# A change to a kernel

A Trainium2 kernel in raw Bass. Each change is traced through the code before it is run; then its result is given, and at the end why.

## The inputs

From the reference program:

~~~python
kernel_name = 'mk_macaron_d1_jaxref_r8_aafb87'
_drawn_inputs = setup_inputs
def setup_inputs(seed: int=0):
    np.random.seed(seed)
    _w = jnp.asarray
    def _L0_attn_setup():
        import jax, jax.numpy as jnp
        import numpy as np
        B, T, V = (4, 512, 128)
        DECAY_INIT = 3.0
        key = jax.random.key(seed)
        k_x, = jax.random.split(key, 1)
        x = jax.random.normal(k_x, (B, T, V), dtype=jnp.float32)
        return {'x': x, 'decay_logit': jnp.asarray(DECAY_INIT, dtype=jnp.float32), 'out_scale': jnp.asarray(0.1, dtype=jnp.float32), 'q_scale': jnp.ones((V,), dtype=jnp.float32), 'k_scale': jnp.ones((V,), dtype=jnp.float32)}
    _L0_attn_in = _L0_attn_setup()
    def _L0_ffn_setup():
        import jax, jax.numpy as jnp
        import numpy as np
        B, S, H, D, E = (4, 128, 128, 512, 8)
        key = jax.random.key(seed)
        ks = jax.random.split(key, 12)
        def init(k, shape, fan_in):
            return jax.random.normal(k, shape, jnp.float32) / np.float32(np.sqrt(fan_in))
        return {'x': jax.random.normal(ks[0], (B, S, H), jnp.float32), 'Wq': init(ks[1], (H, H), H), 'bq': jnp.zeros((H,), jnp.float32), 'Wk': init(ks[2], (H, H), H), 'bk': jnp.zeros((H,), jnp.float32), 'Wv': init(ks[3], (H, H), H), 'bv': jnp.zeros((H,), jnp.float32), 'Wo': init(ks[4], (H, H), H), 'bo': jnp.zeros((H,), jnp.float32), 'Wg': init(ks[5], (H, E), H), 'bg': jnp.zeros((E,), jnp.float32), 'W1': init(ks[6], (E, H, D), H), 'b1': jnp.zeros((E, D), jnp.float32), 'W2': init(ks[7], (E, D, H), D), 'b2': jnp.zeros((E, H), jnp.float32)}
    _L0_ffn_in = _L0_ffn_setup()
    _d = {'L0_attn_x': _L0_attn_in['x'], 'L0_attn_decay_logit': _L0_attn_in['decay_logit'], 'L0_attn_out_scale': _L0_attn_in['out_scale'], 'L0_attn_q_scale': _L0_attn_in['q_scale'], 'L0_attn_k_scale': _L0_attn_in['k_scale'], 'L0_ffn_Wq': _L0_ffn_in['Wq'], 'L0_ffn_bq': _L0_ffn_in['bq'], 'L0_ffn_Wk': _L0_ffn_in['Wk'], 'L0_ffn_bk': _L0_ffn_in['bk'], 'L0_ffn_Wv': _L0_ffn_in['Wv'], 'L0_ffn_bv': _L0_ffn_in['bv'], 'L0_ffn_Wo': _L0_ffn_in['Wo'], 'L0_ffn_bo': _L0_ffn_in['bo'], 'L0_ffn_Wg': _L0_ffn_in['Wg'], 'L0_ffn_bg': _L0_ffn_in['bg'], 'L0_ffn_W1': _L0_ffn_in['W1'], 'L0_ffn_b1': _L0_ffn_in['b1'], 'L0_ffn_W2': _L0_ffn_in['W2'], 'L0_ffn_b2': _L0_ffn_in['b2']}
    _x0 = _d['L0_attn_x']
    _d['L0_attn_x'] = jax.random.normal(jax.random.fold_in(jax.random.key(seed), 1), (8, 256, 128), dtype=_x0.dtype)
    del _x0
    return _d
def setup_inputs(seed=0):
    import zlib
    import numpy as np
    out = dict(_drawn_inputs(seed))
    spreads = {'L0_attn_q_scale': (1.0, 0.2),
     'L0_attn_k_scale': (1.0, 0.2),
     'L0_ffn_bq': (0.0, 0.8),
     'L0_ffn_bk': (0.0, 0.8),
     'L0_ffn_bv': (0.0, 0.1),
     'L0_ffn_bo': (0.0, 0.1),
     'L0_ffn_bg': (0.0, 0.779),
     'L0_ffn_b1': (0.0, 0.406),
     'L0_ffn_b2': (0.0, 0.278)}
    factors = {}
    for name, (base, spread) in spreads.items():
        noise = np.random.default_rng([zlib.crc32(name.encode()), seed]).standard_normal(out[name].shape)
        drawn = base * np.exp(spread * noise) if base else spread * noise
        out[name] = jnp.asarray(drawn.astype(out[name].dtype))
    for name, factor in factors.items():
        out[name] = (out[name] * factor).astype(out[name].dtype)
    return out
~~~

## The kernel

This version passes the check below. Parts that the changes do not touch are left out, as marked.

~~~python
from contextlib import ExitStack
import concourse.bass as bass
from concourse import mybir
F32 = mybir.dt.float32
F32R = mybir.dt.float32r
ALU = mybir.AluOpType
ACT = mybir.ActivationFunctionType
AX_X = mybir.AxisListType.X
P = 128
NCH = 4
CH = 512
TL = CH // P
SEQ = 256
NB = CH // SEQ
NE = 8
DQ = 4
UNITS = NE * DQ
PHASES = 2 * NCH
EPS = 1e-5
LAG = 3
NU = 2
# ... lines 22 to 30 stand in the diff
AT_AT = (13, 15)
AT_C, AT_A, AT_LG, AT_GT = 17, 19, 22, 26
AT_FOLD = 7
AT_RNORM = 8
AT_VT = 12
# ... lines 36 to 43 stand in the diff
            return ctx.enter_context(nc.sbuf_tensor(name, shape, dt))
        def bank(name):
            return ctx.enter_context(nc.psum_tensor(name, [P, 512], F32))
# ... lines 47 to 75 stand in the diff
        v = sb("v", [P, TL, P])
        st_p = sb("st_p", [P, TL, 6])
        mv_p = sb("mv_p", [P, TL, 2])
        rs_p = sb("rs_p", [P, 2, TL])
        st_r = sb("st_r", [P, TL, 6])
        mv_r = sb("mv_r", [P, TL, 2])
        rs_r = sb("rs_r", [P, 2, TL])
        uT = sb("uT", [P, CH])
        qT = sb("qT", [P, CH])
        kT = sb("kT", [P, CH])
# ... lines 86 to 90 left out
        attn = sb("attn", [P, NB, 2, SEQ])
        attnT = sb("attnT", [P, NB, 2, SEQ])
        cT = sb("cT", [P, CH])
        facc = sb("facc", [P, 2, CH])
        zhi = sb("zhi", [P, 2, CH], F32R)
        zlo = sb("zlo", [P, 2, CH], F32R)
        lg = sb("lg", [P, TL, NE])
        lmx = sb("lmx", [P, TL])
        lsh = sb("lsh", [P, TL, NE])
        lex = sb("lex", [P, TL, NE])
        lsm = sb("lsm", [P, TL])
        lrc = sb("lrc", [P, TL])
        gts = sb("gts", [P, TL, NE])
        gT = sb("gT", [NE, CH])
        gbc = sb("gbc", [P, 2, NE, CH])
        hF = sb("hF", [P, NHF, CH])
        hhi = sb("hhi", [P, NHS, CH], F32R)
        hlo = sb("hlo", [P, NHS, CH], F32R)
        gated = sb("gated", [P, 2, CH])
        rqT = sb("rqT", [P, CH])
        rkT = sb("rkT", [P, CH])
        pT = sb("pT", [P, NB, 384])
        up_ps = [bank(f"up_ps{i}") for i in range(NU)]
# ... lines 114 to 132 stand in the diff
        up_ready, relu_done = sem("up_ready"), sem("relu_done")
        hi_act_done, hi_vec_done, lo_done = sem("hi_act_done"), sem("hi_vec_done"), sem("lo_done")
        down_ready, gate_done, sum_done = sem("down_ready"), sem("gate_done"), sem("sum_done")
        p_stat, p_var, p_eps, p_rstd, p_u = (sem(f"p_{n}") for n in ("stat", "var", "eps", "rstd", "u"))
        r_stat, r_var, r_eps, r_rstd, r_v = (sem(f"r_{n}") for n in ("stat", "var", "eps", "rstd", "v"))
        uT_ready, uT_done = sem("uT_ready"), sem("uT_done")
        q_ready, q_done = sem("q_ready"), sem("q_done")
        k_ready, k_done = sem("k_ready"), sem("k_done")
        sc_ready, smx_done, nmx_done = sem("sc_ready"), sem("smx_done"), sem("nmx_done")
        exp_done, rsum_done, attn_done = sem("exp_done"), sem("rsum_done"), sem("attn_done")
        at_ready, at_done = sem("at_ready"), sem("at_done")
        c_ready, c_done = sem("c_ready"), sem("c_done")
        a_ready, z_done, zhi_done, zlo_done = sem("a_ready"), sem("z_done"), sem("zhi_done"), sem("zlo_done")
        lg_ready, lg_done, lmx_done, lsh_done = sem("lg_ready"), sem("lg_done"), sem("lmx_done"), sem("lsh_done")
        lex_done, lsm_done, lrc_done, gts_done = sem("lex_done"), sem("lsm_done"), sem("lrc_done"), sem("gts_done")
        gT_ready, gT_done = sem("gT_ready"), sem("gT_done")
        gates_out = sem("gates_out")
        gbc_in = [sem(f"gbc_in{i}") for i in range(2)]
        fold_ready, fold_done = sem("fold_ready"), sem("fold_done")
        vT_ready, rqk_done = sem("vT_ready"), sem("rqk_done")
        rsc_ready, pT_done = sem("rsc_ready"), sem("pT_done")
        r_ready, rx_done = sem("r_ready"), sem("rx_done")
        stored = sem("stored")
        per_phase = {True: HI_ON_ACT.count(True), False: HI_ON_ACT.count(False)}
        def hi_count(j, n, on_act):
            return per_phase[on_act] * j + HI_ON_ACT[:n + 1].count(on_act)
        def rows_of(chunk):
            return xs[:, bass.ds(chunk * TL, TL), :] if not isinstance(chunk, int) else \
                xs[:, chunk * TL:(chunk + 1) * TL, :]
# ... lines 162 to 185 stand in the diff
                if k >= 2:
                    sp.wait_ge(gbc_in[par], 16 * (k // 2))
                sp.dma_start(gates_dram[par], gT[:, :]).then_inc(gates_out, 16)
                sp.wait_ge(gates_out, 16 * (k + 1))
                if k >= 2:
                    sp.wait_ge(gate_done, NE * (k - 1))
                sp.dma_start(gbc[:, par, :, :], gates_dram[par:par + 1].to_broadcast([P, NE, CH])
                             ).then_inc(gbc_in[par], 16)
# ... lines 194 to 202 stand in the diff
            for j in range(PHASES):
                if j > NCH:
                    store(j - 1)
                if j + 1 < PHASES:
                    spread_gates(j + 1)
            store(PHASES - 1)
            sp.wait_ge(stored, 16 * NCH)
        @block.tensor
        def _(pe):
            def up(j, n):
# ... lines 213 to 219 stand in the diff
                    pe.wait_ge(relu_done, T - NU + 1)
# ... lines 221 to 228 stand in the diff
                if j == 0 and d == 0:
                    pe.wait_ge(wlo_done, 2 * e + 2)
# ... lines 231 to 243 stand in the diff
                    last = pe.transpose(dst[:, t * P:(t + 1) * P], src_of(t), ident)
                last.then_inc(done, 1)
            def p_uT(k):
                pe.wait_ge(p_u, k + 1)
                if k >= 1:
                    pe.wait_ge(gT_done, k)
# ... lines 250 to 259 stand in the diff
                keys = kT[:, b * SEQ:(b + 1) * SEQ]
                for i in range(2):
                    last = pe.matmul(p_ps[1 - b][:, i * SEQ:(i + 1) * SEQ],
                                     qT[:, b * SEQ + i * P:b * SEQ + (i + 1) * P], keys, start=True, stop=True)
                last.then_inc(sc_ready, 1)
            def p_attnT(k, b):
                pe.wait_ge(attn_done, NB * k + b + 1)
                for kt in range(2):
                    for i in range(2):
                        at = kt * SEQ + i * P
                        last = pe.transpose(p_ps[1 - b][:, at:at + P], attn[:, b, i, kt * P:(kt + 1) * P], ident)
                last.then_inc(at_ready, 1)
            def p_context(k):
                pe.wait_ge(at_done, NB * (k + 1))
                for b in range(NB):
                    for kt in range(2):
                        last = pe.matmul(p_ps[1][:, b * SEQ:(b + 1) * SEQ], u[:, 2 * b + kt, :],
                                         attnT[:, b, kt, :], start=(kt == 0), stop=(kt == 1))
                last.then_inc(c_ready, 1)
            def p_project(k):
                pe.wait_ge(c_done, k + 1)
                if k == 0:
                    pe.wait_ge(wvo_done, 1)
                pe.matmul(p_ps[0][:, :], wvo[:, :], cT[:, :], start=True, stop=True).then_inc(a_ready, 1)
            def p_logits(k):
# ... lines 285 to 291 stand in the diff
                for t in range(TL):
                    last = pe.transpose(p_ps[0][0:NE, t * P:(t + 1) * P], gts[:, t, :], ident)
                last.then_inc(gT_ready, 1)
            def fold(j):
                pe.wait_ge(sum_done, NE * (j + 1))
                if 1 <= j <= NCH:
                    pe.wait_ge(rx_done, j)
                elif j > NCH:
                    pe.wait_ge(fold_done, j)
                transpose_tiles(r_ps[0], lambda t: facc[:, j % 2, t * P:(t + 1) * P], fold_ready)
            def r_vT(c):
                pe.wait_ge(r_v, c + 1)
                transpose_tiles(r_ps[1], lambda t: v[:, t, :], vT_ready)
            def r_scores(c, b):
                pe.wait_ge(rqk_done, c + 1)
                o = b * SEQ
                pe.matmul(r_ps[b][:, 0:P], rkT[:, o:o + P], rqT[:, o:o + P], start=True, stop=True)
                pe.matmul(r_ps[b][:, P:P + SEQ], rkT[:, o + P:o + SEQ], rqT[:, o:o + SEQ],
                          start=True, stop=True).then_inc(rsc_ready, 1)
            def r_retrieve(c):
                pe.wait_ge(pT_done, NB * (c + 1))
                for b in range(NB):
                    t0 = r_ps[0][:, (2 * b) * P:(2 * b + 1) * P]
                    t1 = r_ps[0][:, (2 * b + 1) * P:(2 * b + 2) * P]
                    pe.matmul(t0, pT[:, b, 0:P], v[:, 2 * b, :], start=True, stop=False)
# ... lines 317 to 334 stand in the diff
            for b in range(NB):
# ... lines 336 to 344 stand in the diff
                    up(j, n)
                    if n >= LAG:
# ... lines 347 to 352 stand in the diff
                        if j <= NCH:
                            if n == AT_VT:
                                r_vT(j - 1)
                            if n in AT_RSC:
                                r_scores(j - 1, AT_RSC.index(n))
                            if n == AT_R:
                                r_retrieve(j - 1)
                    k = j + 1
                    if k < PHASES:
# ... lines 362 to 374 left out
                            p_project(k)
                        if n == AT_LG:
                            p_logits(k)
                        if n == AT_GT:
                            p_gatesT(k)
            for n in range(UNITS - LAG, UNITS):
                down(PHASES - 1, n)
# ... lines 382 to 414 stand in the diff
                    act.wait_ge(z_done, k)
# ... lines 416 to 426 stand in the diff
                if k >= 1:
                    act.wait_ge(attn_done, NB * (k - 1) + b + 1)
                for i in range(2):
                    last = act.activation(ex[:, b, i, :], p_ps[1 - b][:, i * SEQ:(i + 1) * SEQ], ACT.Exp,
                                          bias=nmx[:, b, i:i + 1], scale=SCALE, accum_out=esum[:, b, i:i + 1])
                last.then_inc(exp_done, 1)
            def p_attnT(k, b):
                act.wait_ge(at_ready, NB * k + b + 1)
                act.copy(attnT[:, b, :, :].rearrange("p a s -> p (a s)"), p_ps[1 - b][:, :]).then_inc(at_done, 1)
            def p_context(k):
                act.wait_ge(c_ready, k + 1)
                act.copy(cT[:, :], p_ps[1][:, :]).then_inc(c_done, 1)
            def p_gate_exp(k):
                act.wait_ge(lsh_done, k + 1)
                act.activation(lex[:, :, :], lsh[:, :, :], ACT.Exp).then_inc(lex_done, 1)
            def p_gatesT(k):
                act.wait_ge(gT_ready, k + 1)
                if k >= 1:
                    act.wait_ge(gates_out, 16 * k)
# ... lines 446 to 460 stand in the diff
            act.copy(wvo[:, :], down_ps[0][:, 0:P]).then_inc(wvo_done, 1)
            for b in range(NB):
                p_exp(0, b)
            for b in range(NB):
                p_attnT(0, b)
# ... lines 466 to 478 stand in the diff
                        if n == 24:
                            act.wait_ge(dcy_vec, 2)
                            act.activation(dcy[:, 3:4], dcy[:, 2:3], ACT.Exp, scale=-1.0).then_inc(dcy_act, 1)
                            act.wait_ge(dcy_act, 1)
# ... lines 483 to 489 stand in the diff
                    if k < PHASES:
                        if n == AT_UT:
                            p_uT(k)
                        if n == AT_Q:
                            p_q(k)
                        if n == AT_K:
                            p_k(k)
# ... lines 497 to 502 left out
                        if n == AT_LG:
                            p_gate_exp(k)
                        if n == AT_GT:
                            p_gatesT(k)
        @block.vector
        def _(dve):
            def hi(j, n):
                T = UNITS * j + n
                if T >= NHS:
                    dve.wait_ge(down_ready, T - NHS + 1)
                dve.wait_ge(relu_done, T + 1)
                dve.tensor_copy(hhi[:, T % NHS, :], hF[:, T % NHF, :]).then_inc(hi_vec_done, 1)
            def lo(j, n):
                T = UNITS * j + n
                if T >= NHS:
                    dve.wait_ge(down_ready, T - NHS + 1)
                dve.wait_ge(hi_act_done if HI_ON_ACT[n] else hi_vec_done, hi_count(j, n, HI_ON_ACT[n]))
                dve.tensor_tensor(hlo[:, T % NHS, :], hF[:, T % NHF, :], hhi[:, T % NHS, :].bitcast(F32),
                                  ALU.subtract).then_inc(lo_done, 1)
            def gate(j, e):
                G = NE * j + e
                dve.wait_ge(down_ready, UNITS * j + DQ * (e + 1))
                if e == 0:
                    dve.wait_ge(gbc_in[j % 2], 16 * (j // 2 + 1))
# ... lines 527 to 533 stand in the diff
                    last = dve.bn_stats(st[:, t, :], row_tile(chunk, t))
                last.then_inc(stat, 1)
                dve.wait_ge(stat, count)
                for t in range(TL):
                    last = dve.bn_aggr(mv[:, t, :], st[:, t, :])
                last.then_inc(var, 1)
                dve.wait_ge(var, count)
                dve.tensor_scalar(rs[:, 0, :], mv[:, :, 1], EPS, None, ALU.add).then_inc(eps, 1)
            def norm_apply(chunk, count, dst, mv, rs, rstd, done):
                dve.wait_ge(rstd, count)
                for t in range(TL):
                    last = dve.tensor_scalar(dst[:, t, :], row_tile(chunk, t), mv[:, t, 0:1], rs[:, 1, t:t + 1],
                                             ALU.subtract, ALU.mult)
                last.then_inc(done, 1)
            def p_norm_stats(k):
                c = k % NCH
                if k == 1:
                    dve.wait_ge(xrest_in, 16)
                if k >= NCH:
                    dve.wait_ge(rx_done, c + 1)
                norm_stats(c, k + 1, st_p, mv_p, rs_p, p_stat, p_var, p_eps)
            def p_norm(k):
                if k >= 1:
                    dve.wait_ge(c_ready, k)
                norm_apply(k % NCH, k + 1, u, mv_p, rs_p, p_rstd, p_u)
            def p_max(k, b):
                dve.wait_ge(sc_ready, NB * k + b + 1)
                dve.tensor_reduce(smx[:, b, :], p_ps[1 - b][:, :].rearrange("p (i s) -> p i s", i=2),
                                  AX_X, ALU.max).then_inc(smx_done, 1)
                dve.wait_ge(smx_done, NB * k + b + 1)
                dve.tensor_scalar(nmx[:, b, :], smx[:, b, :], -SCALE, None, ALU.mult).then_inc(nmx_done, 1)
            def p_attn(k, b):
# ... lines 566 to 568 left out
                for i in range(2):
                    last = dve.tensor_scalar(attn[:, b, i, :], ex[:, b, i, :], rsum[:, b, i:i + 1], None, ALU.mult)
                last.then_inc(attn_done, 1)
            def p_z(k):
                par = k % 2
                dve.wait_ge(a_ready, k + 1)
                if k == 0:
                    dve.wait_ge(bvo_done, 1)
                dve.scalar_tensor_tensor(out=facc[:, par, :], in0=p_ps[0][:, :], scalar=bvo[:, 0:1],
                                         in1=uT[:, :], op0=ALU.add, op1=ALU.add).then_inc(z_done, 1)
                dve.wait_ge(z_done, k + 1)
                dve.tensor_copy(zhi[:, par, :], facc[:, par, :]).then_inc(zhi_done, 1)
            def p_zlo(k):
                par = k % 2
                dve.wait_ge(zhi_done, k + 1)
                dve.tensor_tensor(zlo[:, par, :], facc[:, par, :], zhi[:, par, :].bitcast(F32),
# ... lines 585 to 594 stand in the diff
                dve.tensor_tensor(lsh[:, :, :], lg[:, :, :], lmx[:, :].unsqueeze(2).to_broadcast([P, TL, NE]),
                                  ALU.subtract).then_inc(lsh_done, 1)
            def p_gate_norm(k):
                dve.wait_ge(lex_done, k + 1)
                dve.tensor_reduce(lsm[:, :], lex[:, :, :], AX_X, ALU.add).then_inc(lsm_done, 1)
                dve.wait_ge(lsm_done, k + 1)
                dve.reciprocal(lrc[:, :], lsm[:, :]).then_inc(lrc_done, 1)
                dve.wait_ge(lrc_done, k + 1)
                dve.tensor_tensor(gts[:, :, :], lex[:, :, :], lrc[:, :].unsqueeze(2).to_broadcast([P, TL, NE]),
                                  ALU.mult).then_inc(gts_done, 1)
            def fold(j):
                dve.wait_ge(fold_ready, j + 1)
                rows = rows_of(j % NCH)
                dve.scalar_tensor_tensor(out=rows, in0=r_ps[0][:, :].rearrange("p (t h) -> p t h", t=TL),
                                         scalar=0.5, in1=rows, op0=ALU.mult, op1=ALU.add).then_inc(fold_done, 1)
# ... lines 610 to 613 left out
                norm_apply(c, c + 1, v, mv_r, rs_r, r_rstd, r_v)
            def r_decay(c, b):
                dve.wait_ge(rsc_ready, NB * c + b + 1)
                dve.wait_ge(dmask_done, 1)
                dve.tensor_tensor(pT[:, b, :], r_ps[b][:, 0:384], dmask[:, :], ALU.mult).then_inc(pT_done, 1)
            def r_add(c):
# ... lines 620 to 649 stand in the diff
                        if j <= NCH:
                            if n == AT_RNORM:
                                r_norm_stats(j - 1)
                            if n == AT_RNORM + 2:
                                r_norm(j - 1)
                            if n in AT_RSC:
# ... lines 656 to 658 left out
                    if k < PHASES:
# ... lines 660 to 671 left out
                        if n == AT_LG:
                            p_gate_shift(k)
                        if n == AT_LG + 1:
                            p_gate_norm(k)
                    if j == 0 and n == 26:
                        dve.wait_ge(dcy_act, 2)
                        dve.wait_ge(dcy_vec, 3)
# ... lines 679 to 685 stand in the diff
                    m = n - LAG - 1
                    if m >= 0 and m % DQ == DQ - 1:
                        gate(j, m // DQ)
                    elif m < 0 and (m + UNITS) % DQ == DQ - 1 and j >= 1:
                        gate(j - 1, NE - 1)
            gate(PHASES - 1, NE - 1)
            fold(PHASES - 1)
        @block.gpsimd
        def _(pool):
            def rstd(count, rs, eps, done):
                pool.wait_ge(eps, count)
# ... lines 697 to 706 stand in the diff
                pool.wait_ge(gate_done, G + 1)
                if G >= 1:
                    pool.wait_ge(sum_done, G)
                acc = facc[:, j % 2, :]
                pool.tensor_tensor(acc, acc, gated[:, e % 2, :], ALU.add).then_inc(sum_done, 1)
            pool.memset(mhalf[:, :], -0.5).then_inc(mhalf_set, 1)
# ... lines 713 to 716 left out
            for j in range(PHASES):
                if j + 1 < PHASES:
                    rstd(j + 2, rs_p, p_eps, p_rstd)
                if j >= 1:
                    add(j - 1, NE - 1)
                    if j <= NCH:
                        rstd(j, rs_r, r_eps, r_rstd)
                for e in range(NE - 1):
                    if j == 0 and e + 2 < NE:
                        split_w_lo(e + 2)
# ... lines 727 to 755 stand in the diff
~~~

## The check

Each version is built for the chip and then run in the instruction-level simulator with its race detector on. The run must end, and the outputs must be finite and agree with the reference within bounds. A version can fail by a data race, a semaphore race, a deadlock, NaN or inf, wrong values, a read of memory that it has not written, or a refusal by the build. The simulator fills memory that was never written with NaN and refuses most reads of bytes that still belong to an earlier tile. The race detector takes semaphore waits and drains, with what follows from them, as order. Queue order serves between TensorE's matmuls and transposes, except in the row-tile case below; on another engine it does not order a compute instruction's write after an earlier compute instruction's read, whatever the distance. It also counts as data races, when nothing orders them, two engines on one PSUM bank and 32-partition quadrant, reads included; two matmuls from different row tiles of one tiling mode into one bank and quadrant; and two Pool instructions in which different Q7 cores both read or both write the same 16 partitions, the cores being counted from each operand's start partition. A wait on an engine's compute instruction covers its earlier compute instructions. Most reads of SBUF or PSUM bytes last written under another tensor's name are refused, padding included.

## Change 1, to the kernel above

~~~diff
--- before.py
+++ after.py
@@ -22,9 +22,11 @@
 NWR = 4
 NHF = 4
 NHS = 4
-ROW_B1, ROW_B2 = 0, 32
-ROW_BQ, ROW_BK, ROW_BV, ROW_BO, ROW_QS, ROW_KS = range(40, 46)
-NROWS = 46
+COL_B1, COL_B2 = 0, 32
+COL_BQ, COL_BK, COL_BV, COL_BO, COL_QS, COL_KS, COL_DECAY, COL_OSCALE = range(40, 48)
+COL_BG = 48
+NCOLS = COL_BG + NE
+NATTN = 4 * P + NE
 AT_NORM = 0
 AT_UT, AT_Q, AT_K = 5, 7, 8
 AT_SC = (9, 10)
@@ -36,8 +38,7 @@
 AT_RSC = (14, 16)
 AT_R = 19
 HI_ON_ACT = [n % 2 == 0 for n in range(UNITS)]
-def macaron(nc, x, decay_logit, out_scale, q_scale, k_scale, Wq, bq, Wk, bk, Wv, bv, Wo, bo,
-            Wg, bg, W1, b1, W2, b2, shapes, gates_dram, out):
+def macaron(nc, x, experts, attn_weights, params, identity, decay_shapes, gates_dram, out):
     ctx = ExitStack()
     with ctx:
         def sb(name, shape, dt=F32):
@@ -47,29 +48,21 @@
         def sem(name):
             return ctx.enter_context(nc.semaphore(name))
         xs = sb("xs", [P, NCH * TL, P])
-        w1raw = sb("w1raw", [P, NWR, CH])
-        w2raw = sb("w2raw", [P, NWR, CH])
+        wraw = sb("wraw", [P, NWR, 2, CH])
         w1hi = sb("w1hi", [P, NE, CH], F32R)
         w1lo = sb("w1lo", [P, NE, CH], F32R)
         w2hi = sb("w2hi", [P, NE, CH], F32R)
         w2lo = sb("w2lo", [P, NE, CH], F32R)
-        wq = sb("wq", [P, P])
-        wk = sb("wk", [P, P])
-        wv = sb("wv", [P, P])
-        wo = sb("wo", [P, P])
-        wvT = sb("wvT", [P, P])
+        wattn = sb("wattn", [P, NATTN])
+        wq, wk, wvT, wo = (wattn[:, i * P:(i + 1) * P] for i in range(4))
+        wg = wattn[:, 4 * P:NATTN]
         wvo = sb("wvo", [P, P])
         bvo = sb("bvo", [P, 1])
-        wg = sb("wg", [P, NE])
-        bg_all = sb("bg_all", [P, NE])
-        prow = sb("prow", [NROWS, P])
-        pcol = sb("pcol", [P, NROWS])
-        shp = sb("shp", [P, P + 2 * 384])
-        ident = shp[:, 0:P]
-        expo = shp[:, P:P + 384]
-        causal = shp[:, P + 384:P + 768]
+        pcol = sb("pcol", [P, NCOLS])
+        ident_t = sb("ident_t", [P, P])
+        ident = ident_t[:, :]
+        shp = sb("shp", [P, 2, 384])
         dcy = sb("dcy", [P, 8])
-        oscale = sb("oscale", [P, 1])
         dmask = sb("dmask", [P, 384])
         mhalf = sb("mhalf", [P, TL])
         u = sb("u", [P, TL, P])
@@ -114,19 +107,16 @@
         down_ps = [bank(f"down_ps{i}") for i in range(2)]
         p_ps = [bank(f"p_ps{i}") for i in range(2)]
         r_ps = [bank(f"r_ps{i}") for i in range(2)]
+        x0_in = sem("x0_in")
+        ident_in = sem("ident_in")
+        wattn_in = sem("wattn_in")
+        params_in = sem("params_in")
         shapes_in = sem("shapes_in")
-        x0_in = sem("x0_in")
         xrest_in = sem("xrest_in")
-        prow_in = sem("prow_in")
-        wattn_in = sem("wattn_in")
-        bcast_in = sem("bcast_in")
-        w1_in = [sem(f"w1_in{e}") for e in range(NE)]
-        w2_in = [sem(f"w2_in{e}") for e in range(NE)]
+        w_in = [sem(f"w_in{e}") for e in range(NE)]
         mhalf_set = sem("mhalf_set")
         whi_done = sem("whi_done")
         wlo_done = sem("wlo_done")
-        pcolT_ready, pcol_done = sem("pcolT_ready"), sem("pcol_done")
-        wvT_ready, wvT_done = sem("wvT_ready"), sem("wvT_done")
         wvo_ready, wvo_done = sem("wvo_ready"), sem("wvo_done")
         bvo_ready, bvo_done = sem("bvo_ready"), sem("bvo_done")
         dcy_vec, dcy_act, dmask_done = sem("dcy_vec"), sem("dcy_act"), sem("dmask_done")
@@ -162,24 +152,16 @@
         def row_tile(chunk, t):
             return xs[:, bass.ds(chunk * TL + t, 1), :] if not isinstance(chunk, int) else \
                 xs[:, chunk * TL + t, :]
-        def dram_rows(t, chunk0, n):
-            return t.rearrange("b s h -> (b s) h").rearrange("(t p) h -> p t h", p=P)[
-                :, chunk0 * TL:(chunk0 + n) * TL, :]
         block = ctx.enter_context(nc.Block())
         @block.sync
         def _(sp):
-            sp.dma_start(rows_of(0), dram_rows(x, 0, 1)).then_inc(x0_in, 16)
-            sp.dma_start(shp[:, :], shapes).then_inc(shapes_in, 16)
-            for w, dst in ((Wq, wq), (Wk, wk), (Wv, wv), (Wo, wo), (Wg, wg)):
-                sp.dma_start(dst[:, :], w).then_inc(wattn_in, 16)
+            sp.dma_start(rows_of(0), x[:, 0:TL, :]).then_inc(x0_in, 16)
+            sp.dma_start(ident, identity).then_inc(ident_in, 16)
+            sp.dma_start(pcol[:, :], params).then_inc(params_in, 16)
             def load_expert(e):
                 if e >= NWR:
-                    sp.wait_ge(wlo_done, 2 * (e - NWR) + 1)
-                sp.dma_start(w1raw[:, e % NWR, :], W1[e]).then_inc(w1_in[e], 16)
-                if e >= NWR:
                     sp.wait_ge(wlo_done, 2 * (e - NWR) + 2)
-                sp.dma_start(w2raw[:, e % NWR, :].rearrange("p (c h) -> p c h", c=DQ),
-                             W2[e].rearrange("(c p) h -> p c h", p=P)).then_inc(w2_in[e], 16)
+                sp.dma_start(wraw[:, e % NWR, :, :], experts[:, e, :, :]).then_inc(w_in[e], 16)
             def spread_gates(k):
                 par = k % 2
                 sp.wait_ge(gT_done, k + 1)
@@ -194,9 +176,11 @@
             def store(j):
                 c = j % NCH
                 sp.wait_ge(fold_done, j + 1)
-                sp.dma_start(dram_rows(out, c, 1), rows_of(c)).then_inc(stored, 16)
+                sp.dma_start(out[:, c * TL:(c + 1) * TL, :], rows_of(c)).then_inc(stored, 16)
             for e in range(NWR):
                 load_expert(e)
+            sp.dma_start(xs[:, TL:, :], x[:, TL:, :]).then_inc(xrest_in, 16)
+            sp.dma_start(shp[:, :, :], decay_shapes).then_inc(shapes_in, 16)
             spread_gates(0)
             for e in range(NWR, NE):
                 load_expert(e)
@@ -213,7 +197,7 @@
                 e, d = divmod(n, DQ)
                 T = UNITS * j + n
                 if n == 0:
-                    pe.wait_ge(zlo_done, j + 1)
+                    pe.wait_ge(zhi_done, j + 1)
                 if j == 0 and d == 0:
                     pe.wait_ge(wlo_done, 2 * e + 1)
                 if T >= NU:
@@ -221,8 +205,10 @@
                 dst = up_ps[n % NU][:, :]
                 cols = slice(P * d, P * d + P)
                 pe.matmul(dst, w1lo[:, e, cols], zhi[:, j % 2, :], start=True, stop=False)
-                pe.matmul(dst, w1hi[:, e, cols], zlo[:, j % 2, :], start=False, stop=False)
-                pe.matmul(dst, w1hi[:, e, cols], zhi[:, j % 2, :], start=False, stop=True).then_inc(up_ready, 1)
+                pe.matmul(dst, w1hi[:, e, cols], zhi[:, j % 2, :], start=False, stop=False)
+                if n == 0:
+                    pe.wait_ge(zlo_done, j + 1)
+                pe.matmul(dst, w1hi[:, e, cols], zlo[:, j % 2, :], start=False, stop=True).then_inc(up_ready, 1)
             def down(j, n):
                 e, d = divmod(n, DQ)
                 T = UNITS * j + n
@@ -231,13 +217,14 @@
                 G = NE * j + e
                 if d == 0 and G >= 2:
                     pe.wait_ge(gate_done, G - 1)
-                pe.wait_ge(lo_done, T + 1)
+                pe.wait_ge(hi_act_done if HI_ON_ACT[n] else hi_vec_done, hi_count(j, n, HI_ON_ACT[n]))
                 dst = down_ps[e % 2][:, :]
                 cols = slice(P * d, P * d + P)
                 h = T % NHS
                 pe.matmul(dst, w2lo[:, e, cols], hhi[:, h, :], start=(d == 0), stop=False)
-                pe.matmul(dst, w2hi[:, e, cols], hlo[:, h, :], start=False, stop=False)
-                pe.matmul(dst, w2hi[:, e, cols], hhi[:, h, :], start=False, stop=(d == DQ - 1)
+                pe.matmul(dst, w2hi[:, e, cols], hhi[:, h, :], start=False, stop=False)
+                pe.wait_ge(lo_done, T + 1)
+                pe.matmul(dst, w2hi[:, e, cols], hlo[:, h, :], start=False, stop=(d == DQ - 1)
                           ).then_inc(down_ready, 1)
             def transpose_tiles(dst, src_of, done):
                 for t in range(TL):
@@ -250,10 +237,10 @@
                 transpose_tiles(p_ps[0], lambda t: u[:, t, :], uT_ready)
             def p_q(k):
                 pe.wait_ge(uT_done, k + 1)
-                pe.matmul(p_ps[1][:, :], wq[:, :], uT[:, :], start=True, stop=True).then_inc(q_ready, 1)
+                pe.matmul(p_ps[1][:, :], wq, uT[:, :], start=True, stop=True).then_inc(q_ready, 1)
             def p_k(k):
                 pe.wait_ge(uT_done, k + 1)
-                pe.matmul(p_ps[0][:, :], wk[:, :], uT[:, :], start=True, stop=True).then_inc(k_ready, 1)
+                pe.matmul(p_ps[0][:, :], wk, uT[:, :], start=True, stop=True).then_inc(k_ready, 1)
             def p_scores(k, b):
                 pe.wait_ge(q_done, k + 1)
                 pe.wait_ge(k_done, k + 1)
@@ -285,7 +272,7 @@
                 pe.wait_ge(z_done, k + 1)
                 for t in range(TL):
                     last = pe.matmul(p_ps[1][:, t * NE:(t + 1) * NE], facc[:, k % 2, t * P:(t + 1) * P],
-                                     wg[:, :], start=True, stop=True)
+                                     wg, start=True, stop=True)
                 last.then_inc(lg_ready, 1)
             def p_gatesT(k):
                 pe.wait_ge(gts_done, k + 1)
@@ -317,18 +304,14 @@
                     pe.matmul(t0, pT[:, b, P:2 * P], v[:, 2 * b + 1, :], start=False, stop=True)
                     last = pe.matmul(t1, pT[:, b, 2 * P:3 * P], v[:, 2 * b + 1, :], start=True, stop=True)
                 last.then_inc(r_ready, 1)
-            pe.wait_ge(shapes_in, 16)
+            pe.wait_ge(ident_in, 16)
             p_uT(0)
-            pe.wait_ge(wattn_in, 16 * 5)
+            pe.wait_ge(wattn_in, 16)
             p_q(0)
             p_k(0)
-            pe.wait_ge(prow_in, 16 * 8)
-            pe.transpose(up_ps[0][:, 0:NROWS], prow[:, :], ident[0:NROWS, 0:NROWS]).then_inc(pcolT_ready, 1)
-            pe.transpose(up_ps[1][:, 0:P], wv[:, :], ident).then_inc(wvT_ready, 1)
-            pe.wait_ge(wvT_done, 1)
-            pe.matmul(down_ps[0][:, 0:P], wvT[:, :], wo[:, :], start=True, stop=True).then_inc(wvo_ready, 1)
-            pe.wait_ge(pcol_done, 1)
-            pe.matmul(down_ps[1][:, 0:1], wo[:, :], pcol[:, ROW_BV:ROW_BV + 1], start=True, stop=True
+            pe.matmul(down_ps[0][:, 0:P], wvT, wo, start=True, stop=True).then_inc(wvo_ready, 1)
+            pe.wait_ge(params_in, 16)
+            pe.matmul(down_ps[1][:, 0:1], wo, pcol[:, COL_BV:COL_BV + 1], start=True, stop=True
                       ).then_inc(bvo_ready, 1)
             for b in range(NB):
                 p_scores(0, b)
@@ -336,9 +319,6 @@
                 p_attnT(0, b)
             p_context(0)
             p_project(0)
-            p_logits(0)
-            p_gatesT(0)
-            pe.wait_ge(wvo_done, 1)
             pe.wait_ge(bvo_done, 1)
             for j in range(PHASES):
                 for n in range(UNITS):
@@ -347,6 +327,10 @@
                         down(j, n - LAG)
                     elif j >= 1:
                         down(j - 1, UNITS + n - LAG)
+                    if j == 0 and n == 0:
+                        p_logits(0)
+                    if j == 0 and n == 2:
+                        p_gatesT(0)
                     if j >= 1:
                         if n == AT_FOLD:
                             fold(j - 1)
@@ -382,33 +366,25 @@
             fold(PHASES - 1)
         @block.scalar
         def _(act):
-            for row, src in ((ROW_B1, b1.rearrange("e (c d) -> (e c) d", c=DQ)), (ROW_B2, b2)):
-                act.dma_start(prow[row:row + src.shape[0], :], src).then_inc(prow_in, 16)
-            for row, src in ((ROW_BQ, bq), (ROW_BK, bk), (ROW_BV, bv), (ROW_BO, bo),
-                             (ROW_QS, q_scale), (ROW_KS, k_scale)):
-                act.dma_start(prow[row:row + 1, :], src.rearrange("(a h) -> a h", a=1)).then_inc(prow_in, 16)
-            act.dma_start(bg_all[:, :], bg.rearrange("(a e) -> a e", a=1).to_broadcast([P, NE])).then_inc(bcast_in, 16)
-            act.dma_start(dcy[:, 0:1], decay_logit.to_broadcast([P, 1])).then_inc(bcast_in, 16)
-            act.dma_start(oscale[:, :], out_scale.to_broadcast([P, 1])).then_inc(bcast_in, 16)
-            act.dma_start(xs[:, TL:, :], dram_rows(x, 1, NCH - 1)).then_inc(xrest_in, 16)
+            act.dma_start(wattn[:, :], attn_weights).then_inc(wattn_in, 16)
             def relu(j, n):
                 T = UNITS * j + n
                 act.wait_ge(up_ready, T + 1)
                 if T >= NHF:
                     act.wait_ge(lo_done, T - NHF + 1)
                 act.activation(hF[:, T % NHF, :], up_ps[n % NU][:, :], ACT.Relu,
-                               bias=pcol[:, ROW_B1 + n:ROW_B1 + n + 1]).then_inc(relu_done, 1)
+                               bias=pcol[:, COL_B1 + n:COL_B1 + n + 1]).then_inc(relu_done, 1)
             def hi(j, n):
                 T = UNITS * j + n
+                act.wait_ge(up_ready, T + 1)
                 if T >= NHS:
                     act.wait_ge(down_ready, T - NHS + 1)
-                act.wait_ge(relu_done, T + 1)
-                act.copy(hhi[:, T % NHS, :], hF[:, T % NHF, :]).then_inc(hi_act_done, 1)
+                act.activation(hhi[:, T % NHS, :], up_ps[n % NU][:, :], ACT.Relu,
+                               bias=pcol[:, COL_B1 + n:COL_B1 + n + 1]).then_inc(hi_act_done, 1)
             def split_w_hi(e):
-                act.wait_ge(w1_in[e], 16)
-                act.copy(w1hi[:, e, :], w1raw[:, e % NWR, :]).then_inc(whi_done, 1)
-                act.wait_ge(w2_in[e], 16)
-                act.copy(w2hi[:, e, :], w2raw[:, e % NWR, :]).then_inc(whi_done, 1)
+                act.wait_ge(w_in[e], 16)
+                act.copy(w1hi[:, e, :], wraw[:, e % NWR, 0, :]).then_inc(whi_done, 1)
+                act.copy(w2hi[:, e, :], wraw[:, e % NWR, 1, :]).then_inc(whi_done, 1)
             def p_uT(k):
                 act.wait_ge(uT_ready, k + 1)
                 if k >= 1:
@@ -416,11 +392,11 @@
                 act.copy(uT[:, :], p_ps[0][:, :]).then_inc(uT_done, 1)
             def p_q(k):
                 act.wait_ge(q_ready, k + 1)
-                act.activation(qT[:, :], p_ps[1][:, :], ACT.Identity, bias=pcol[:, ROW_BQ:ROW_BQ + 1]
+                act.activation(qT[:, :], p_ps[1][:, :], ACT.Identity, bias=pcol[:, COL_BQ:COL_BQ + 1]
                                ).then_inc(q_done, 1)
             def p_k(k):
                 act.wait_ge(k_ready, k + 1)
-                act.activation(kT[:, :], p_ps[0][:, :], ACT.Identity, bias=pcol[:, ROW_BK:ROW_BK + 1]
+                act.activation(kT[:, :], p_ps[0][:, :], ACT.Identity, bias=pcol[:, COL_BK:COL_BK + 1]
                                ).then_inc(k_done, 1)
             def p_exp(k, b):
                 act.wait_ge(nmx_done, NB * k + b + 1)
@@ -446,15 +422,11 @@
                 act.copy(gT[:, :], p_ps[0][0:NE, :]).then_inc(gT_done, 1)
             def r_qk(c):
                 act.wait_ge(vT_ready, c + 1)
-                act.activation(rqT[:, :], r_ps[1][:, :], ACT.Copy, scale=pcol[:, ROW_QS:ROW_QS + 1])
-                act.activation(rkT[:, :], r_ps[1][:, :], ACT.Copy, scale=pcol[:, ROW_KS:ROW_KS + 1]
+                act.activation(rqT[:, :], r_ps[1][:, :], ACT.Copy, scale=pcol[:, COL_QS:COL_QS + 1])
+                act.activation(rkT[:, :], r_ps[1][:, :], ACT.Copy, scale=pcol[:, COL_KS:COL_KS + 1]
                                ).then_inc(rqk_done, 1)
             p_uT(0)
-            act.wait_ge(pcolT_ready, 1)
-            act.copy(pcol[:, :], up_ps[0][:, 0:NROWS]).then_inc(pcol_done, 1)
-            act.wait_ge(wvT_ready, 1)
-            act.copy(wvT[:, :], up_ps[1][:, 0:P]).then_inc(wvT_done, 1)
-            act.wait_ge(pcol_done, 1)
+            act.wait_ge(params_in, 16)
             p_q(0)
             p_k(0)
             act.wait_ge(wvo_ready, 1)
@@ -466,13 +438,15 @@
             split_w_hi(0)
             p_context(0)
             split_w_hi(1)
-            p_gate_exp(0)
-            p_gatesT(0)
             for j in range(PHASES):
                 for n in range(UNITS):
-                    relu(j, n)
                     if HI_ON_ACT[n]:
                         hi(j, n)
+                    relu(j, n)
+                    if j == 0 and n == 0:
+                        p_gate_exp(0)
+                    if j == 0 and n == 2:
+                        p_gatesT(0)
                     if j == 0:
                         if n % 3 == 1 and n // 3 + 2 < NE:
                             split_w_hi(n // 3 + 2)
@@ -483,7 +457,8 @@
                             act.activation(dcy[:, 4:5], dcy[:, 3:4], ACT.Ln, bias=1.0).then_inc(dcy_act, 1)
                         if n == 27:
                             act.wait_ge(dcy_vec, 4)
-                            act.activation(dmask[:, :], expo, ACT.Exp, scale=dcy[:, 6:7]).then_inc(dcy_act, 1)
+                            act.wait_ge(shapes_in, 16)
+                            act.activation(dmask[:, :], shp[:, 0, :], ACT.Exp, scale=dcy[:, 6:7]).then_inc(dcy_act, 1)
                     if 1 <= j <= NCH and n == AT_VT:
                         r_qk(j - 1)
                     k = j + 1
@@ -527,7 +502,7 @@
                 if G >= 2:
                     dve.wait_ge(sum_done, G - 1)
                 dve.scalar_tensor_tensor(out=gated[:, e % 2, :], in0=down_ps[e % 2][:, :],
-                                         scalar=pcol[:, ROW_B2 + e:ROW_B2 + e + 1],
+                                         scalar=pcol[:, COL_B2 + e:COL_B2 + e + 1],
                                          in1=gbc[:, j % 2, e, :], op0=ALU.add, op1=ALU.mult).then_inc(gate_done, 1)
             def norm_stats(chunk, count, st, mv, rs, stat, var, eps):
                 for t in range(TL):
@@ -585,10 +560,8 @@
                                   ALU.subtract).then_inc(zlo_done, 1)
             def p_gate_shift(k):
                 dve.wait_ge(lg_ready, k + 1)
-                if k == 0:
-                    dve.wait_ge(bcast_in, 48)
                 dve.tensor_tensor(lg[:, :, :], p_ps[1][:, 0:TL * NE].rearrange("p (t e) -> p t e", t=TL),
-                                  bg_all[:, :].unsqueeze(1).to_broadcast([P, TL, NE]), ALU.add).then_inc(lg_done, 1)
+                                  pcol[:, COL_BG:COL_BG + NE].unsqueeze(1).to_broadcast([P, TL, NE]), ALU.add).then_inc(lg_done, 1)
                 dve.wait_ge(lg_done, k + 1)
                 dve.tensor_reduce(lmx[:, :], lg[:, :, :], AX_X, ALU.max).then_inc(lmx_done, 1)
                 dve.wait_ge(lmx_done, k + 1)
@@ -620,30 +593,31 @@
                 dve.wait_ge(r_ready, c + 1)
                 rows = rows_of(c)
                 dve.scalar_tensor_tensor(out=rows, in0=r_ps[0][:, :].rearrange("p (t h) -> p t h", t=TL),
-                                         scalar=oscale[:, 0:1], in1=rows, op0=ALU.mult, op1=ALU.add
+                                         scalar=pcol[:, COL_OSCALE:COL_OSCALE + 1], in1=rows, op0=ALU.mult, op1=ALU.add
                                          ).then_inc(rx_done, 1)
             dve.wait_ge(x0_in, 16)
             p_norm_stats(0)
             p_norm(0)
             dve.wait_ge(bvo_ready, 1)
-            dve.wait_ge(pcol_done, 1)
-            dve.tensor_tensor(bvo[:, :], down_ps[1][:, 0:1], pcol[:, ROW_BO:ROW_BO + 1], ALU.add).then_inc(bvo_done, 1)
+            dve.wait_ge(params_in, 16)
+            dve.tensor_tensor(bvo[:, :], down_ps[1][:, 0:1], pcol[:, COL_BO:COL_BO + 1], ALU.add).then_inc(bvo_done, 1)
             for b in range(NB):
                 p_max(0, b)
             for b in range(NB):
                 p_attn(0, b)
             p_z(0)
             p_zlo(0)
-            p_gate_shift(0)
-            p_gate_norm(0)
-            dve.wait_ge(bcast_in, 48)
-            dve.tensor_scalar(dcy[:, 1:2], dcy[:, 0:1], -1.0, None, ALU.mult).then_inc(dcy_vec, 1)
+            dve.tensor_scalar(dcy[:, 1:2], pcol[:, COL_DECAY:COL_DECAY + 1], -1.0, None, ALU.mult).then_inc(dcy_vec, 1)
             dve.wait_ge(dcy_vec, 1)
-            dve.tensor_tensor(dcy[:, 2:3], dcy[:, 0:1], dcy[:, 1:2], ALU.max).then_inc(dcy_vec, 1)
-            dve.tensor_scalar(dcy[:, 5:6], dcy[:, 0:1], 0.0, None, ALU.min).then_inc(dcy_vec, 1)
+            dve.tensor_tensor(dcy[:, 2:3], pcol[:, COL_DECAY:COL_DECAY + 1], dcy[:, 1:2], ALU.max).then_inc(dcy_vec, 1)
+            dve.tensor_scalar(dcy[:, 5:6], pcol[:, COL_DECAY:COL_DECAY + 1], 0.0, None, ALU.min).then_inc(dcy_vec, 1)
             for j in range(PHASES):
                 k = j + 1
                 for n in range(UNITS):
+                    if j == 0 and n == 0:
+                        p_gate_shift(0)
+                    if j == 0 and n == 1:
+                        p_gate_norm(0)
                     if j >= 1:
                         if n == AT_FOLD:
                             fold(j - 1)
@@ -679,7 +653,7 @@
                         dve.tensor_tensor(dcy[:, 6:7], dcy[:, 5:6], dcy[:, 4:5], ALU.subtract).then_inc(dcy_vec, 1)
                     if j == 0 and n == 29:
                         dve.wait_ge(dcy_act, 3)
-                        dve.tensor_tensor(dmask[:, :], dmask[:, :], causal, ALU.mult).then_inc(dmask_done, 1)
+                        dve.tensor_tensor(dmask[:, :], dmask[:, :], shp[:, 1, :], ALU.mult).then_inc(dmask_done, 1)
                     if not HI_ON_ACT[n]:
                         hi(j, n)
                     lo(j, n)
@@ -697,10 +671,10 @@
                 pool.tensor_tensor(rs[:, 1, :], rs[:, 0, :], mhalf[:, :], ALU.pow).then_inc(done, 1)
             def split_w_lo(e):
                 pool.wait_ge(whi_done, 2 * e + 1)
-                pool.tensor_tensor(w1lo[:, e, :], w1raw[:, e % NWR, :], w1hi[:, e, :].bitcast(F32), ALU.subtract
+                pool.tensor_tensor(w1lo[:, e, :], wraw[:, e % NWR, 0, :], w1hi[:, e, :].bitcast(F32), ALU.subtract
                                    ).then_inc(wlo_done, 1)
                 pool.wait_ge(whi_done, 2 * e + 2)
-                pool.tensor_tensor(w2lo[:, e, :], w2raw[:, e % NWR, :], w2hi[:, e, :].bitcast(F32), ALU.subtract
+                pool.tensor_tensor(w2lo[:, e, :], wraw[:, e % NWR, 1, :], w2hi[:, e, :].bitcast(F32), ALU.subtract
                                    ).then_inc(wlo_done, 1)
             def add(j, e):
                 G = NE * j + e
@@ -727,29 +701,37 @@
                     add(j, e)
             add(PHASES - 1, NE - 1)
 SCALE = float(P) ** -0.5
-_INS = ["L0_attn_x", "L0_attn_decay_logit", "L0_attn_out_scale", "L0_attn_q_scale", "L0_attn_k_scale",
-        "L0_ffn_Wq", "L0_ffn_bq", "L0_ffn_Wk", "L0_ffn_bk", "L0_ffn_Wv", "L0_ffn_bv", "L0_ffn_Wo",
-        "L0_ffn_bo", "L0_ffn_Wg", "L0_ffn_bg", "L0_ffn_W1", "L0_ffn_b1", "L0_ffn_W2", "L0_ffn_b2"]
 def kernel(**inputs):
     import numpy as np
     import concourse.bacc as bacc
     from concourse.bass_utils import run_bass_kernel_spmd as run
-    nc = bacc.Bacc("TRN2", target_bir_lowering=False, num_devices=1)
-    arrays, args = {}, []
-    for name in _INS:
-        a = np.ascontiguousarray(inputs[name])
-        if a.ndim == 0:
-            a = a.reshape(1, 1)
-        arrays[f"in_{name}"] = a
-        args.append(nc.dram_tensor(f"in_{name}", a.shape, mybir.dt.from_np(a.dtype), kind="ExternalInput").ap())
+    def ffn(name):
+        return np.asarray(inputs["L0_ffn_" + name])
+    def attn(name):
+        return np.asarray(inputs["L0_attn_" + name])
+    x = attn("x")
+    x_rows = np.ascontiguousarray(x.reshape(-1, P, P).transpose(1, 0, 2))
+    w1 = ffn("W1").transpose(1, 0, 2)
+    w2 = ffn("W2").reshape(NE, DQ, P, P).transpose(2, 0, 1, 3).reshape(P, NE, CH)
+    experts = np.ascontiguousarray(np.stack([w1, w2], axis=2))
+    attn_weights = np.concatenate([ffn("Wq"), ffn("Wk"), ffn("Wv").T, ffn("Wo"), ffn("Wg")], axis=1)
+    vectors = [ffn("b1").reshape(NE * DQ, P), ffn("b2")]
+    vectors += [a.reshape(1, P) for a in (ffn("bq"), ffn("bk"), ffn("bv"), ffn("bo"),
+                                          attn("q_scale"), attn("k_scale"))]
+    everywhere = [attn("decay_logit").reshape(1), attn("out_scale").reshape(1), ffn("bg")]
+    params = np.concatenate([np.concatenate(vectors).T,
+                             np.broadcast_to(np.concatenate(everywhere), (P, 2 + NE))], axis=1)
     s = np.arange(P)[:, None]
     diff = np.concatenate([s - np.arange(P)[None, :], s + P - np.arange(SEQ)[None, :]], axis=1)
-    shapes = np.concatenate([np.eye(P), np.maximum(diff - 1, 0), diff > 0], axis=1).astype(np.float32)
-    arrays["shapes"] = shapes
-    args.append(nc.dram_tensor("shapes", shapes.shape, F32, kind="ExternalInput").ap())
+    decay_shapes = np.stack([np.maximum(diff - 1, 0), diff > 0], axis=1).astype(np.float32)
+    nc = bacc.Bacc("TRN2", target_bir_lowering=False, num_devices=1)
+    arrays = {"x_rows": x_rows, "experts": experts, "attn_weights": attn_weights, "params": params,
+              "identity": np.eye(P, dtype=np.float32), "decay_shapes": decay_shapes}
+    arrays = {name: np.ascontiguousarray(a) for name, a in arrays.items()}
+    args = [nc.dram_tensor(name, a.shape, mybir.dt.from_np(a.dtype), kind="ExternalInput").ap()
+            for name, a in arrays.items()]
     args.append(nc.dram_tensor("gates_scratch", (2, NE, CH), F32, kind="Internal").ap())
-    x = inputs["L0_attn_x"]
-    args.append(nc.dram_tensor("out_0", tuple(x.shape), F32, kind="ExternalOutput").ap())
+    args.append(nc.dram_tensor("out_rows", x_rows.shape, F32, kind="ExternalOutput").ap())
     macaron(nc, *args)
     r = run(nc, [arrays], core_ids=[0])
-    return r.results[0]["out_0"]
+    return r.results[0]["out_rows"].transpose(1, 0, 2).reshape(x.shape)
~~~

### Trace

1. The diff in order.
 - Constants: `ROW_*` become `COL_*`; bg, decay and out_scale become columns of `pcol` (56 columns).
 - Signature and SBUF: `wraw` replaces `w1raw`/`w2raw`; `wattn` holds wq, wk, wvT, wo, wg; `ident_t` and `shp` are split.
 - Semaphores: `ident_in`, `params_in`, `w_in` are new; `prow_in`, `bcast_in`, `pcolT_ready`, `pcol_done`, `wvT_*` go.
 - SP: packed loads, `load_expert` with one wait, xrest and shapes after the first four experts.
 - PE: `up` and `down` put the lo-operand matmul last behind a later wait; the start-up transposes go; `p_logits(0)` and `p_gatesT(0)` move into phase 0 at n=0 and n=2.
 - ACT: `hi` reads `up_ps` with its own Relu and precedes `relu`; `split_w_hi` uses `w_in`; gate steps move.
 - DVE: bias columns, `p_gate_shift(0)` at n=0, `p_gate_norm(0)` at n=1, `causal` from `shp`.
 - Pool: `wraw` operands. Host: packing in numpy.

2. Packing. `vectors` gives 32+8+6 = 46 rows, transposed to 46 columns; then decay at 46, out_scale at 47, bg at 48..55. `range(40, 48)` names 40..47 and `COL_BG = 48`, so the columns agree. `attn_weights` is 4*128+8 = 520 = `NATTN`, with `Wv.T` in the third place, as the old transpose produced. For `w2`, `reshape(NE, DQ, P, P).transpose(2, 0, 1, 3)` gives [p, e, c, h], the old "p c h" order per expert. The output is transposed back by the inverse permutation. Values agree.

3. Loads and first reads. Who covers `pcol`? ACT has `act.wait_ge(params_in, 16)` before `p_q(0)`, DVE before `bvo`, PE before its bias matmul; each precedes that engine's later reads. `wattn` is waited for once on PE by `wattn_in` 16 before `p_q(0)`, and wg, wo, wvT share that load. `ident_in` precedes `p_uT(0)`. `shp[:, 0, :]` is read behind ACT's `shapes_in`; DVE's `shp[:, 1, :]` follows `dcy_act` 3, which the ACT instruction behind that wait increments. These reads are covered.

4. `wraw` reuse. Expert 4 takes slot 0 after `wlo_done` 2, both Pool subtractions of expert 0. The second one waits `whi_done` 2, so both ACT copies have read the slot too. Expert 7 waits for 8, all of expert 3. No overwrite of a live slot appears.

5. Removed PE waits. `pe.wait_ge(wvo_done, 1)` before the loop goes, but `p_project(0)` still carries `if k == 0: pe.wait_ge(wvo_done, 1)`, and `bvo_done` remains. So `down_ps[0]` and `down_ps[1]` are evacuated before `down` writes them. `up_ps` is no longer written at start-up.

6. Can the moved gate steps deadlock? PE issues up(0,0), then `p_logits(0)`, waiting only on `z_done`. DVE at n=0 waits `lg_ready`, computes `lsh`, then runs lo(0,0). ACT at n=0 runs hi, relu, then `p_gate_exp(0)`, waiting `lsh_done`. DVE at n=1 takes `lex_done`. PE at n=2 does up(0,2), which needs `relu_done` 1, then `p_gatesT(0)`, which needs `gts_done` from DVE's n=1. ACT at n=2 follows relu(0,2). The order is acyclic. `gT` reaches SP before down of expert 0 is gated.

7. `up` operand order. The first two matmuls use `zhi` behind `zhi_done`; the third reads `zlo` behind `zlo_done` j+1 at n=0, which serves later n in PE queue order. In `down`, the first two matmuls read `hhi` behind the hi semaphore, and the last reads `hlo` behind `lo_done` T+1. `down_ready` rides on that last one, so `hhi` and `hlo` slots are released after both readers.

8. ACT `hi` against the `up_ps` bank. hi(T) reads `up_ps[n % NU]`; up(T+2) waits `relu_done` T+1. relu(T) comes after hi(T) on ACT, and a wait on an engine's compute instruction covers its earlier compute instructions, so the bank is safe. For odd n, DVE `hi` still has `dve.wait_ge(relu_done, T + 1)`.

9. What orders `hF` for `lo`? Before the change, ACT `hi` began with `act.wait_ge(relu_done, T + 1)` and read `hF`, so `hi_act_done` implied relu(T) had finished. That wait is removed, and the loop now reads
 `if HI_ON_ACT[n]: hi(j, n)` then `relu(j, n)`.
 The DVE `lo` is unaltered: `dve.wait_ge(hi_act_done if HI_ON_ACT[n] else hi_vec_done, hi_count(...))`, then it reads `hF[:, T % NHF, :]`.

10. By hand at T=0: ACT runs hi(0,0), giving `hi_act_done` 1, then relu(0,0) writes `hF[:,0,:]` and increments `relu_done` to 1. DVE lo(0,0) waits `hi_count(0,0,True)` = 1 and reads `hF[:,0,:]`. `hi_act_done` 1 covers only what precedes hi, not relu after it. Does another DVE wait supply it? `p_gate_shift(0)` just before waits `lg_ready`, from PE after `z_done`; PE has waited on no `relu_done` there, since `T >= NU` is false for T=0. `p_gate_norm(0)`, whose `lex_done` would cover relu(0,0), comes only at n=1, after lo(0,0). So no edge joins the write to the read.

11. A middle trip, T=4: hi(0,4) raises `hi_act_done` to 3, and lo(0,4) waits for 3. The last DVE wait on `relu_done` was for T=3, value 4; relu(0,4) makes 5. Nothing printed supplies it. At T=30 of the last phase the case is the same. Odd n are covered by DVE's own wait. The Trainium skill's big-picture page says engines run in parallel and synchronize only through semaphores, so the gap is a real cross-engine one.

12. Could lo(0,0) show as an unwritten read instead? The `p_gate_shift` chain delays it, so relu(0,0) may well have landed in time; the unordered write and read remain on every schedule. In later slots the stale data would be finite. The reverse direction holds: relu(T) waits `lo_done` T-3.

13. Weighing: packing, loads, slots and the moved gates hold. The fault is the RAW on `hF` between ACT `relu` and DVE `lo` at every even n, first at lo(0,0), certain on any schedule. The forecast is a data race report; NaN or wrong numbers would be a timing-dependent consequence ranked below it.

Verdict before the run: it fails with a data race (chance of passing: 3 in 100).

### Result

The version failed with a data race.

~~~text
RaceCondition: Single-core race (core 0)
READ(hF) without proper synchronization with prior op WRITE(hF) which is Activation instruction #18, but this READ is only synchronized with Activation instructions through #17.
Prior Instruction I-3038 : ACT Activation wait:S[up_ready]>=1 out=[dt.float32@hF_set:[[2048, 128], [1, 512]]] in=[dt.float32@up_ps0_set:[[512, 128], [1, 512]], dt.float32@pcol_set:[[56, 128], [1, 1]], 1, 0] func=ActivationFunctionType.Relu  update:S[relu_done]++1
Current Instruction I-4474 : DVE TensorTensor wait:S[hi_act_done]>=1 out=[dt.float32r@hlo_set:[[2048, 128], [1, 512]]] in=[dt.float32@hF_set:[[2048, 128], [1, 512]], dt.float32@hhi_set:[[2048, 128], [1, 512]]] op=AluOpType.subtract  update:S[lo_done]++1
~~~

## Trying a fix

Steps 9 to 11 found this: the READ of hF is `lo` at T=0, its `hi_act_done` 1 covers ACT only through #17, and `relu`'s write is #18. DVE needs `relu_done` T+1 beside the hi wait; every even unit shares this line.

~~~diff
--- before.py
+++ after.py
@@ -492,4 +492,5 @@
                 if T >= NHS:
                     dve.wait_ge(down_ready, T - NHS + 1)
+                dve.wait_ge(relu_done, T + 1)
                 dve.wait_ge(hi_act_done if HI_ON_ACT[n] else hi_vec_done, hi_count(j, n, HI_ON_ACT[n]))
                 dve.tensor_tensor(hlo[:, T % NHS, :], hF[:, T % NHF, :], hhi[:, T % NHS, :].bitcast(F32),
~~~

`relu` increments `relu_done` once per unit, so T+1 on DVE covers the write of unit T's `hF` slot, and `hi_act_done` still covers `hhi`. No cycle arises: relu(T) waits only for up(T) and `lo_done` T-3, both earlier than lo(T). For odd units the wait repeats the one in DVE's `hi`. The remaining risk is a second fault that this race hid, in the moved gate steps or in left-out lines; the printed waits show none. Chance of passing: 91 in 100.

The patched version passed the check.

The pass confirms that the added wait closes the race on `hF` and that the check finds no second fault; the patched version was not run on a chip. The patch cures the fault. The forecast's "`relu(T)` waits only for up(T) and `lo_done` T-3" leaves out queue order: on even units `hi(T)` stands before it and, from T=4, waits `down_ready` T-3.

## Why change 1 failed

Rule, as the message applies it: a wait on a compute instruction covers it and the engine's earlier compute instructions, not the next one. Before the change, `relu` came first on ACT, and `hi` carried `act.wait_ge(relu_done, T + 1)` and read `hF`, so `hi_act_done` implied that `hF` was written.

A chip would be exposed too: the Trainium skill's big-picture page says that engines run in parallel and synchronize only through semaphores, so `lo` may read a slot not yet written or still holding an earlier unit.

The trace in hindsight. Steps 9 and 10 decided it: the wait dropped from ACT `hi`, then T=0 traced by hand. Two slips. In step 11, "At T=30 of the last phase" is false, since T is 32*7+30 = 254 there; the point about n=30 does not depend on it. In step 12, "In later slots the stale data would be finite" holds only from T=4: before `relu` at T=2, slot 2 of `hF` has never been written, so a read that came too early there would be of memory never written, which the simulator fills with NaN. The values for T=4 (`hi_act_done` 3, `relu_done` 5) and step 12's `lo_done` T-3 recount correctly. The patched version's pass settles for the check the doubts closed in steps 2 to 8: packing, `wraw` reuse, dropped start-up waits, moved gate steps and PSUM release. Step 10's claim that no other DVE wait supplies the edge passed over the left-out DVE lines 660 to 671, which stand between `p_gate_shift(0)` and `lo(0, 0)`; the message settles that they supply none.

To carry over. When a producer is reordered or rewired to bypass a buffer, list every consumer that relied on its semaphore to imply the buffer's write, and check that each is still ordered after the instruction that writes it, by a wait on it, by a wait on a later compute instruction of its engine, or by what else follows from waits and drains.
